# A change to a kernel

A Trainium2 kernel in raw Bass. Each change is traced through the code before it is run; then its result is given, and at the end why.

## The inputs

The reference program's inputs, by name, type and shape:

~~~text
x: float32 [8, 256, 256]
ctx_1024: float32 [8, 256, 256]
mask_BxS2_ff1: float32 [8, 256]
g_xattn: float32 [2]
g_ffn: float32 [2]
L0_ffn_Wg: float32 [256, 16]
L0_ffn_bg: float32 [16]
L0_ffn_W1: float32 [16, 256, 1024]
L0_ffn_b1: float32 [16, 1024]
L0_ffn_W2: float32 [16, 1024, 256]
L0_ffn_b2: float32 [16, 256]
L1_xattn_wq: float32 [256, 256]
L1_xattn_wk: float32 [256, 256]
L1_xattn_wv: float32 [256, 256]
L1_xattn_ln_gamma: float32 [256]
L1_xattn_ln_beta: float32 [256]
L1_xattn_dense_w: float32 [256, 256]
L1_xattn_dense_b: float32 [256]
L1_ffn_rn_g: float32 [256]
L1_ffn_rn_b: float32 [256]
L1_ffn_router_w: float32 [8, 256]
L1_ffn_router_b: float32 [8]
L1_ffn_ln_g: float32 [8, 256]
L1_ffn_ln_b: float32 [8, 256]
L1_ffn_w1: float32 [8, 256, 1024]
L1_ffn_b1: float32 [8, 1024]
L1_ffn_w2: float32 [8, 1024, 256]
L1_ffn_b2: float32 [8, 256]
~~~

## The kernel

This version passes the check below. Parts that the changes do not touch are left out, as marked.

~~~python
from contextlib import ExitStack
import numpy as np
import concourse.bass as bass
from concourse import mybir
F32, BF16, I32, U32 = mybir.dt.float32, mybir.dt.bfloat16, mybir.dt.int32, mybir.dt.uint32
ACT = mybir.ActivationFunctionType
ALU = mybir.AluOpType
AX = mybir.AxisListType
P = 128
B, S, D = 8, 256, 256
NT = B * S // P
H, DH = 16, 16
HU = 8
NU = 2 * B
# ... lines 15 to 19 left out
class Unit:
    def __init__(self, c, reg=None):
        self.c, self.reg = c, reg
    def __add__(self, d):
        return Unit(self.c + d, self.reg)
    def __sub__(self, d):
        return Unit(self.c - d, self.reg)
    def times(self, a, b=0):
        return a * self.c + b if self.reg is None else self.reg * (4 * a) + (a * self.c + b)
    def over4(self, a, b=0):
        return a * (self.c // 4) + b if self.reg is None else self.reg * a + (a * (self.c // 4) + b)
    def tile(self):
        return 2 * (self.c // 2) if self.reg is None else self.reg * 4 + 2 * (self.c // 2)
    def turn(self, m, a):
        k = a * (self.c // m + 1)
        return k if self.reg is None else self.reg * (a * (4 // m)) + k
    def mod(self, m):
        return self.c % m
    def valid(self):
        return self.reg is not None or 0 <= self.c < NU
    def prepared(self):
        return self.reg is not None or 0 <= self.c <= NU
# ... lines 42 to 50 left out
def over_units(e, step, first=-2, last=NU + 2):
    for n in range(first, LOOP_FROM):
# ... lines 53 to 56 left out
    for n in range(LOOP_FROM + 4 * LOOPS, last + 1):
        step(Unit(n))
def attention(nc, top, a, K):
    x_sb, ctx_sb, gates, identf = K["x"], K["ctx"], K["gates"], K["identf"]
    x, ctx_in, g_x, g_f = a["x"], a["ctx_1024"], a["g_xattn"], a["g_ffn"]
    with ExitStack() as ctx:
        sb = lambda n, s, d: ctx.enter_context(nc.sbuf_tensor("a_" + n, s, d))
        ps = lambda n, s, d: ctx.enter_context(nc.psum_tensor(n, s, d))
        sem = top
        stats, mv, vare, mhalf, rstd, nmr = K["ln"]
# ... lines 67 to 102 left out
        s_xw, s_zr, s_nm = sem("s_xw"), sem("s_zr"), sem("s_nm")
# ... lines 104 to 106 left out
        def _(e):
# ... lines 108 to 110 left out
            load(x_sb, x, 0, s_x)
# ... lines 112 to 114 left out
            for i in range(1, NX):
                load(x_sb, x, i, s_x)
            for i in range(1, NX):
                load(ctx_sb, ctx_in, i, s_cx)
            def step(n):
# ... lines 120 to 125 left out
                if u.prepared():
                    r = u.mod(2)
                    wait(e, s_p3, u.times(2, 2))
                    if u.reg is not None or u.c >= 2:
# ... lines 130 to 134 left out
                if u.prepared():
                    wait(e, s_s2, (u - 4).times(4, 4))
                    cnt = 48 * (u.c // 2 + 1) if u.reg is None else u.reg * 96 + 48 * (u.c // 2 + 1)
# ... lines 138 to 144 left out
            over_units(e, step, -2, NU)
            e.wait_ge(s_q6[NU % 4], 96 * (NU // 4 + 1))
# ... lines 147 to 149 left out
        def _(e):
# ... lines 151 to 156 left out
            e.memset(x_sb[:, NT:, :], 0.0).then_inc(s_cst, 1)
# ... lines 158 to 189 left out
            def step(n):
                if n.reg is None and n.c == 1:
                    for i in range(1, NX):
                        e.wait_ge(s_cx[i], 16)
                first = n.reg is None and n.c < 0
                if first:
# ... lines 196 to 210 left out
                if u.prepared():
                    r = u.mod(2)
                    pr = parts[:, r]
                    wait(e, s_r1, u.times(1, 1))
                    e.tensor_copy(pr[:, 2:4, :].rearrange("p s t -> p (s t)"), res[:]).then_inc(s_p2, 1)
                    wait(e, s_p2, u.times(1, 1))
                    e.tensor_tensor(pr[:, 4, :], res[:, 0:S], pr[:, 2, :], ALU.subtract).then_inc(s_p3, 1)
                    e.tensor_tensor(pr[:, 1, :], res[:, S:2 * S], pr[:, 3, :], ALU.subtract).then_inc(s_p3, 1)
                if (n + 2).prepared() and not first:
                    copy_ctx(n + 3)
                if n.valid():
                    r = n.mod(4)
                    wait(e, s_pv, (n - 4).times(2, 3))
                    e.tensor_copy(v32[:, r, :, :, 0:DH].rearrange("p c h d -> p c h d"),
                                  ctx_sb[:, bass.ds(n.tile(), 2), P * n.mod(2):P * n.mod(2) + P].rearrange(
                                      "p c (h d) -> p c h d", d=DH)).then_inc(s_v, 1)
# ... lines 227 to 232 stand in the diff
            e.memset(K["onesf"][:], 1.0).then_inc(s_zr, 1)
            e.wait_ge(s_zr, 4)
            e.affine_select(out=K["tri"][:], in_=K["tri"][:], compare_op=ALU.is_gt, fill=0.0, base=0,
                            pattern=[[1, P]], channel_multiplier=-1).then_inc(s_zr, 1)
            e.wait_ge(s_zr, 5)
        @block.scalar
        def _(e):
            def normalise(n):
                wait(e, s_tt, (n - 2).times(1, 1))
                for c in range(2):
                    t = n.tile() + c
                    e.activation(qn[:, n.mod(2), c:c + 1, :], x_sb[:, bass.ds(t, 1), P * n.mod(2):P * n.mod(2) + P],
                                 ACT.Identity, bias=nmr[:, bass.ds(t, 1)], scale=rstd[:, bass.ds(t, 1)]).then_inc(s_qn, 1)
            def evac(m, g):
                k = m.times(2, g + 1)
                wait(e, s_pv, k)
# ... lines 249 to 255 left out
            def step(n):
                m, u = n - 2, n + 2
                first = n.reg is None and n.c < 0
                if first:
# ... lines 260 to 264 left out
                if u.prepared():
                    wait(e, s_tt, u.times(1, 1))
                    if u.reg is not None or u.c >= 2:
                        v = u - 2
                        cnt = 48 * (v.c // 2 + 1) if v.reg is None else v.reg * 96 + 48 * (v.c // 2 + 1)
# ... lines 270 to 272 left out
                if (n - 1).valid():
                    w = n - 1
                    wait(e, s_mt, w.times(1, 1))
                    if w.reg is not None or w.c >= 2:
# ... lines 277 to 285 left out
                if n.reg is None and n.c == 1:
                    e.wait_ge(s_nm, 4)
                if u.prepared() and not first:
# ... lines 289 to 297 left out
        def _(e):
# ... lines 299 to 302 left out
            def statistics(g):
                sl = slice(4 * g, 4 * g + 4)
                e.wait_ge(s_x[g], 16)
                for t in range(4 * g, 4 * g + 4):
                    e.bn_stats(stats[:, t, :], x_sb[:, t, :]).then_inc(s_dv, 1)
# ... lines 308 to 314 left out
            def norm(m, g):
# ... lines 316 to 318 left out
                e.reciprocal(rz[:], tr[:, :, :, DH]).then_inc(s_xw, 1)
                wait(e, s_xw, m.times(4, 2 * g + 1))
# ... lines 321 to 327 left out
                xs = x_sb[:, bass.ds(m.tile(), 2), c0:c0 + 4 * DH]
                e.tensor_tensor(xs, xs, on[:], ALU.add).then_inc(s_xw, 1)
# ... lines 330 to 338 left out
            def step(n):
# ... lines 340 to 342 left out
                if n.valid():
                    heads(n, 0, 3)
                if u.prepared():
                    wait(e, s_p1, u.times(1, 1))
                    wait(e, s_p3, (u - 1).times(2, 2))
                    e.tensor_tensor(res[:].rearrange("p (s t) -> p s t", s=2), M[:].rearrange("p (s t) -> p s t", s=2),
                                    parts[:, u.mod(2), 0:6:5, :], ALU.subtract).then_inc(s_r1, 1)
                if n.valid():
                    heads(n, 3, 4)
                if (m - 1).valid():
                    norm(m - 1, 1)
                if n.valid():
                    heads(n, 4, 8)
                if n.reg is None and n.c <= 0:
                    statistics(n.c + 3)
                if n.reg is None and n.c <= 1:
# ... lines 359 to 365 stand in the diff
            def split_transposes(u):
                wait(e, s_qn, u.times(2, 2))
                wait(e, s_cu, u.times(1, 1))
                wait(e, s_mte, (u - 4).times(1, 1))
                wait(e, s_r1, u.times(1, 0))
                for s, src in ((0, qn), (1, cu)):
                    for c in range(2):
                        i = e.transpose(M[:, S * s + P * c:S * s + P * c + P], src[:, u.mod(2), c, :], identf[:])
                i.then_inc(s_tt, 1)
            def max_transposes(m):
                wait(e, s_mp, m.times(4, 4))
                wait(e, s_r1, (m + 3).times(1, 1) if (m + 3).prepared() else NU + 1)
                for c in range(2):
                    i = e.transpose(MT[:, c, :], mp[:, m.mod(2), c].rearrange("p f h -> p (f h)"), ident[:])
                i.then_inc(s_mt, 1)
            def pass1(n, h):
# ... lines 382 to 392 left out
            def pass2(m, u):
                r = m.mod(4)
                if u == 0:
                    wait(e, s_m[r], m.over4(16, 16))
                    if m.reg is None and m.c == 0:
# ... lines 398 to 445 left out
    def __init__(self, e, sem, count=0):
        self.e, self.sem, self.count = e, sem, count
# ... lines 448 to 453 left out
E0, CAP = 16, P
E1 = 8
TOK = B * S
PAIRS = 2 * TOK // P
SLOTS = PAIRS + E1 - 1
SKIP = 1 << 16
def clear_rows(e, table, K):
    for i in range(table.shape[0] // 1024):
        e.dma_start(table[i * 1024:(i + 1) * 1024, :].rearrange("(p c) d -> p (c d)", p=P), K["zeros"][:]
                    ).then_inc(K["s_zero"], 16)
        K["n_zero"] += 16
GT = 4
def layer_norm_rows(sem, name, x_sb, out_sb, tmp, twice=False, eps=1e-5, before=None):
    stats, mv, vare, mhalf, rstd, nmr = tmp
    s_st, s_var, s_rs, s_nm, s_out = (sem(name + n) for n in ("_stats", "_var", "_rstd", "_nmr", "_out"))
    groups, powers = NT // GT, 2 if twice else 1
# ... lines 470 to 477 stand in the diff
                for t in tiles:
                    ready = before(e, t)
                e.wait_ge(*ready)
            for t in tiles:
                e.bn_stats(stats[:, t, :], x_sb[:, t, :]).then_inc(s_st, 1)
            done[0] += GT
            e.wait_ge(s_st, done[0])
            for t in tiles:
                e.bn_aggr(mv[:, t, :], stats[:, t, :]).then_inc(s_st, 1)
            done[0] += GT
            e.wait_ge(s_st, done[0])
            e.tensor_scalar(vare[:, cols(g)], mv[:, cols(g), 1], eps, None, ALU.add).then_inc(s_var, 1)
        def again(g):
            e.wait_ge(s_rs, order.index((g, 0)) + 1)
            for other in (rstd[:, cols(g)], rstd[:, cols(g)]):
                e.tensor_tensor(mv[:, cols(g), 1], mv[:, cols(g), 1], other, ALU.mult).then_inc(s_st, 1)
                done[0] += 1
                e.wait_ge(s_st, done[0])
            e.tensor_scalar(vare[:, cols(g)], mv[:, cols(g), 1], eps, None, ALU.add).then_inc(s_var, 1)
        def shift(g):
            e.wait_ge(s_rs, order.index((g, powers - 1)) + 1)
            if twice:
                e.tensor_tensor(rstd[:, cols(g)], rstd[:, cols(g)], stats[:, cols(g), 0], ALU.mult).then_inc(s_st, 1)
# ... lines 501 to 507 stand in the diff
                again(i - 1)
            if 0 <= i - powers < groups:
                shift(i - powers)
    def pool(e):
        for i, (g, second) in enumerate(order):
            e.wait_ge(s_var, i + 1)
            e.tensor_tensor(stats[:, cols(g), 0] if second else rstd[:, cols(g)], vare[:, cols(g)], mhalf[:, cols(g)],
                            ALU.pow).then_inc(s_rs, 1)
    def act(e, t):
        e.wait_ge(s_nm, t // GT + 1)
        e.activation(out_sb[:, t, :], x_sb[:, t, :], ACT.Identity, bias=nmr[:, t:t + 1], scale=rstd[:, t:t + 1]
                     ).then_inc(s_out, 1)
    def act_ahead(e, t):
        ahead = 6
        for u in range(ahead if t == 0 else 0):
            act(e, u)
        if t + ahead < NT:
            act(e, t + ahead)
    return dve, pool, act_ahead, s_out
def first_max(c, e, lg, ne, mx, w, wm, oh, iw):
    sh = [P, NT, ne]
    c(e.tensor_reduce(mx, lg, axis=AX.X, op=ALU.max))
    c(e.tensor_tensor(w, lg, mx.unsqueeze(2).to_broadcast(sh), ALU.is_equal))
    c(e.tensor_tensor(w, w, iw, ALU.mult))
    c(e.tensor_reduce(wm, w, axis=AX.X, op=ALU.max))
# ... lines 533 to 541 left out
def expert_tiles(nc, sem, pre, K, tiles, rows_dram, y_dram, table, func, cols, affine, load, load_small, then=None):
    w1, w2, s_w1, s_w2, ready = K["w1"], K["w2"], K["s_w1"], K["s_w2"], K["w_ready"]
    WR = len(s_w1)
    with ExitStack() as ctx:
        sb = lambda n, s, d: ctx.enter_context(nc.sbuf_tensor(pre + n, s, d))
        ps = lambda n, s, d: ctx.enter_context(nc.psum_tensor(pre + n, s, d))
        rows = sb("rows", [P, 4, D], F32)
# ... lines 549 to 563 left out
        def has(n):
            return n.reg is not None or 0 <= n.c < tiles
        def each(e, step, first, last):
            for n in range(first, 3):
# ... lines 568 to 571 left out
            for n in range(3 + 4 * loops, last + 1):
                step(Unit(n))
        with nc.Block() as block:
            @block.sync
            def _(e):
# ... lines 577 to 582 left out
                def weights(n, second):
                    if has(n) and (n.reg is not None or n.c >= ready):
                        if second:
# ... lines 586 to 596 left out
                if then is not None:
# ... lines 598 to 601 left out
            def _(e):
                def turn_rows(n):
                    wait(e, s_rw[n.mod(4)], n.over4(16, 16))
                    wait(e, s_te, (n - 2).times(1, 1))
                    for k in range(2):
                        i = e.transpose(T[n.mod(2)][:, P * k:P * k + P], rows[:, n.mod(4), P * k:P * k + P], K["identf"][:])
# ... lines 608 to 639 left out
            def _(e):
# ... lines 641 to 651 left out
                if then is not None:
                    then.store(e)
            @block.vector
            def _(e):
# ... lines 656 to 688 left out
                if then is not None:
                    then.add(e)
            @block.gpsimd
            def _(e):
                def fetch(n):
# ... lines 694 to 696 left out
                    e.indirect_dma_start(rows[:, r], None, rows_dram, bass.IndirectOffsetOnAxis(ap=idx[:, r, 0:1], axis=0),
# ... lines 698 to 712 left out
class AddRows:
    def __init__(self, ctx, nc, sem, y_dram, weights, x_sb, out):
        self.y_dram, self.weights, self.x_sb, self.out = y_dram, weights, x_sb, out
# ... lines 716 to 725 left out
    def add(self, e):
        n = len(self.weights)
        for t in range(NT):
            if t % 2 == 0:
                e.wait_ge(self.s_g[t // 2], 16 * n)
            for k in range(n):
                if k:
                    e.wait_ge(self.s_c, t * n + k)
                e.scalar_tensor_tensor(self.x_sb[:, t, :], self.yg[:, k, t, :], self.weights[k][:, t:t + 1],
                                       self.x_sb[:, t, :], ALU.mult, ALU.add).then_inc(self.s_c, 1)
    def store(self, e):
        for t in range(0, NT, 2):
            e.wait_ge(self.s_c, (t + 2) * len(self.weights))
            e.dma_start(self.out.rearrange("b (c p) d -> p (b c) d", p=P)[:, t:t + 2, :], self.x_sb[:, t:t + 2, :]
# ... lines 740 to 744 left out
def store_rows(e, rows_dram, src, s_ln, s):
    for g in range(NT // GT):
        e.wait_ge(s_ln, GT * g + GT)
        e.dma_start(rows_dram.rearrange("(t p) d -> p t d", p=P)[:, GT * g:GT * g + GT, :], src[:, GT * g:GT * g + GT, :]
# ... lines 749 to 752 left out
def list_scaled(e, rhs, part, token_tile, s):
    if part is not None:
# ... lines 755 to 758 left out
def list_products(e, lists, oh_pos, rhs, first, last):
    for t in range(NT):
        i = e.matmul(lists, oh_pos[:, t, :], rhs[:, t].rearrange("p a n -> p (a n)"), start=(first and t == 0),
                     stop=(last and t == NT - 1))
    return i
def list_table(c, e, table, lists, n, f, ii):
    used, part, tile = (lists[:, n * i:n * i + n] for i in range(3))
    c(e.tensor_copy(f[:, 0, :], part))
    c(e.scalar_tensor_tensor(f[:, 0, :], tile, float(P), f[:, 0, :], ALU.mult, ALU.add))
    c(e.scalar_tensor_tensor(f[:, 1, :], used, -float(SKIP), f[:, 0, :], ALU.mult, ALU.add))
    c(e.tensor_scalar(table[:, :, 1], f[:, 1, :], float(SKIP), None, ALU.add))
    c(e.tensor_copy(ii, f[:, 0, :]))
    c(e.tensor_scalar(table[:, :, 0], ii, TOK - 1, None, ALU.bitwise_and))
def switch_layer(nc, sem, a, K):
    x_sb, gates = K["x"], K["gates"]
    with ExitStack() as ctx:
        sb = lambda n, s, d: ctx.enter_context(nc.sbuf_tensor("b_" + n, s, d))
        gk = K["gk0"]
        table = sb("table", [P, E0, 2], I32)
        b1T = sb("b1T", [P, E0 * NJ], F32)
        s_par, s_b1, s_rt, s_sc, s_sd = (sem("b_" + n) for n in ("par", "b1", "rt", "sc", "scaled"))
# ... lines 780 to 786 stand in the diff
            xT = sb2("xT", [P, 4, 2, 2, P], F32)
            lg, w, iw, ex = (sb2(n, [P, NT, E0], F32) for n in ("lg", "w", "iw", "ex"))
            oh = sb2("oh", [P, NT, E0], BF16)
            place = sb2("place", [P, P], F32)
            part, ttile = sb2("part", [P, NT], F32), sb2("ttile", [P, NT], F32)
            ohp = sb2("ohp", [P, NT, P], BF16)
            rhs = sb2("rhs", [P, NT, 3, E0], BF16)
            lf = sb2("lf", [P, 2, E0], F32)
            li = sb2("li", [P, E0], I32)
            t1 = sb2("t1", [P, 8, NT], F32)
            T = [ps2(f"T{i}", [P, 2, 2, P], F32) for i in range(4)]
            L = ps2("L", [P, 512], F32)
# ... lines 799 to 805 stand in the diff
            with nc.Block() as block:
                @block.sync
                def _(e):
                    e.dma_start(wg[:], a["L0_ffn_Wg"].rearrange("(k p) e -> p k e", p=P)).then_inc(s_par, 16)
                    e.dma_start(bg[:], a["L0_ffn_bg"].rearrange("(o n) -> o n", o=1).to_broadcast([P, E0])).then_inc(s_par, 16)
                    e.dma_start(b1r[:], a["L0_ffn_b1"].rearrange("e (j i) -> (e j) i", i=P)).then_inc(s_par, 16)
                    store_rows(e, K["rows"], xn, s_ln, s_sc)
                    for n in range(K["w_ready"]):
                        load_w0(e, a, Unit(n), 0, K["w1"][:, n], K["s_w1"][n])
                        load_w0(e, a, Unit(n), 1, K["w2"][:, n], K["s_w2"][n])
                    e.wait_ge(s_sc, 16 * (NT // GT))
                    e.wait_ge(K["s_zero"], K["n_zero"])
                @block.gpsimd
                def _(e):
# ... lines 820 to 826 stand in the diff
                def _(e):
                    def logits(u):
                        e.wait_ge(s_te, u + 1)
                        for t in range(2):
                            for k in range(2):
                                i = e.matmul(Lv[:, 2 * u + t, :], xT[:, u % 4, t, k, :], wg[:, k, :], start=(k == 0), stop=(k == 1))
                        i.then_inc(s_l, 1)
                    e.wait_ge(s_par, 48)
                    for u in range(NT // 2):
                        e.wait_ge(s_ln, 2 * u + 2)
                        wait(e, s_te, u - 3)
                        for t in range(2):
                            for k in range(2):
                                i = e.transpose(T[u % 4][:, t, k, :], xn[:, 2 * u + t, P * k:P * k + P], K["identf"][:])
                        i.then_inc(s_t, 1)
                        if u >= 2:
# ... lines 843 to 845 left out
                    e.transpose(T[0][:, 0, 0, :], b1r[:], K["identf"][:]).then_inc(s_b1, 1)
                    e.wait_ge(s_r2, AT_OH)
                    prefix_counts(e, Cv, oh, E0, K["tri"], K["onesb"]).then_inc(s_cn, 1)
                    e.wait_ge(s_rt, 2)
                    e.wait_ge(s_sd, 2)
                    list_products(e, L[:, 256:256 + 3 * E0], ohp, rhs, True, True).then_inc(s_cn, 1)
                @block.scalar
                def _(e):
                    for t in range(NT):
                        ln_act(e, t)
                    e.wait_ge(s_b1, 1)
                    e.activation(b1T[:], T[0][:, 0, 0, :], ACT.Copy).then_inc(s_b1, 1)
                    e.wait_ge(s_r2, AT_EX)
                    e.activation(ex[:], ex[:], ACT.Exp).then_inc(s_ex, 1)
                    e.wait_ge(s_io, 4)
                    e.wait_ge(s_rt, 1)
# ... lines 862 to 868 stand in the diff
                        e.tensor_copy(xT[:, u % 4], T[u % 4][:]).then_inc(s_te, 1)
                    e.wait_ge(s_l, NT // 2)
                    e.wait_ge(s_io, N_IO)
                    e.wait_ge(s_par, N_PAR)
                    c = Chain(e, s_r2)
                    mx, wm, pos, keep, sl, g, se = (t1[:, i, :] for i in range(7))
                    c(e.tensor_tensor(lg[:], Lv, bg[:].unsqueeze(1).to_broadcast([P, NT, E0]), ALU.add))
                    first_max(c, e, lg[:], E0, mx, w[:], wm, oh[:], iw[:])
                    assert c.count == AT_OH
                    c(e.tensor_tensor(ex[:], lg[:], mx.unsqueeze(2).to_broadcast([P, NT, E0]), ALU.subtract))
                    assert c.count == AT_EX
                    e.wait_ge(s_cn, 1)
                    c(e.tensor_tensor(w[:], Cv, oh[:], ALU.mult))
                    c(e.tensor_reduce(pos, w[:], axis=AX.X, op=ALU.add))
                    c(e.tensor_scalar(keep, pos, float(CAP), None, ALU.is_lt))
                    r = Chain(e, s_rt)
# ... lines 885 to 892 left out
        def load(e, n, second, dst, s, free):
            free()
            load_w0(e, a, n, second, dst, s)
# ... lines 896 to 898 left out
        expert_tiles(nc, sem, "e0_", K, E0, K["rows"], K["y0"], table, ACT.Relu, NJ, False, load, load_small)
def load_w0(e, a, n, second, dst, s):
    if second:
# ... lines 902 to 905 left out
def linear_attention(nc, sem, a, K):
    x_sb, ctx_sb, gates = K["x"], K["ctx"], K["gates"]
# ... lines 908 to 910 left out
    with ExitStack() as ctx:
        sb = lambda n, s, d=F32: ctx.enter_context(nc.sbuf_tensor("c_" + n, s, d))
# ... lines 913 to 919 left out
        xn = sb("xn", [P, NT, D])
        xT = sb("xT", [P, 2, 2, 2, P])
        qkv = sb("qkv", [P, NT, W3 + 2])
        tmp = sb("tmp", [P, 2, W3])
# ... lines 924 to 937 left out
        mv2 = sb("mv2", [P, 2, 2])
# ... lines 939 to 947 left out
        s_y0, s_add = [sem(f"c_y0{i}") for i in range(NT // GT)], sem("c_add")
        def add_expert(e, t):
            e.wait_ge(s_y0[t // GT], 16)
            e.scalar_tensor_tensor(x_sb[:, t, :], y0[:, t, :], K["gk0"][:, t:t + 1], x_sb[:, t, :], ALU.mult, ALU.add
                                   ).then_inc(s_add, 1)
            return s_add, t + 1
        ln_dve, ln_pool, ln_act, s_ln = layer_norm_rows(sem, "c_ln", x_sb, xn, K["ln"], before=add_expert)
        (s_t, s_tx, s_p, s_sq, s_bn, s_ap, s_af, s_dv) = (sem("c_" + n) for n in ("t", "tx", "p", "sq", "bn", "ap", "af", "dv"))
        s_fin, s_qv, s_gw, s_rl, s_mk = (sem("c_" + n) for n in ("fin", "qv", "gw", "rl", "mk"))
        s_kv, s_bd, s_qt, s_qe, s_at, s_an, s_ot, s_oe, s_dd, s_db, s_d2, s_s2 = (
# ... lines 958 to 1025 left out
        def attend_scalar(e, last_tiles):
            for t in range(NT + LAG + 2):
# ... lines 1028 to 1039 left out
                if 0 <= u < NT:
                    e.wait_ge(s_d2, 4 * u + 2)
                    e.activation(rs2[:, u % 2], mv2[:, u % 2, 1:2], ACT.Sqrt, bias=epsc[:]).then_inc(s_s2, 1)
        def attend_vector(e, last_tile):
# ... lines 1044 to 1059 left out
                    i = e.tensor_tensor(att[:, t % 4, P * h:P * h + P].rearrange("p (h d) -> p h d", d=DH),
                                        AT[r][:, h, 0:P].rearrange("p (h d) -> p h d", d=DH),
                                        zr[:, r, h, :].unsqueeze(2).to_broadcast([P, HU, DH]), ALU.mult)
                i.then_inc(s_an, 1)
            def dense_stats(t):
                e.wait_ge(s_dd, t + 1)
                e.bn_stats(st2[:, t % 2, :], DN[t % 2][:, 0:D]).then_inc(s_d2, 1)
                e.wait_ge(s_d2, 4 * t + 1)
                e.bn_aggr(mv2[:, t % 2, :], st2[:, t % 2, :]).then_inc(s_d2, 1)
            def dense_norm(t):
                r = t % 2
                e.wait_ge(s_d2, 4 * t + 2)
                e.scalar_tensor_tensor(dn[:, r], DN[r][:, 0:D], mv2[:, r, 0:1], gamg[:], ALU.subtract, ALU.mult).then_inc(s_db, 1)
                e.wait_ge(s_s2, t + 1)
                e.reciprocal(rs2[:, r], rs2[:, r]).then_inc(s_d2, 1)
                e.wait_ge(s_d2, 4 * t + 3)
# ... lines 1076 to 1081 stand in the diff
            for t in range(NT + LAG + 2):
                if t % 2 == 0 and t // 2 + 1 < B:
                    block_diag(t // 2 + 1)
                if 0 <= t - 1 < NT:
                    divide(t - 1)
                if 0 <= t - LAG - 2 < NT:
                    dense_stats(t - LAG - 2)
                    dense_norm(t - LAG - 2)
        with nc.Block() as block:
            @block.sync
            def _(e):
                for g in range(NT // GT):
                    e.dma_start(y0[:, GT * g:GT * g + GT, :], K["y0"].rearrange("(t p) d -> p t d", p=P)[:, GT * g:GT * g + GT, :]
                                ).then_inc(s_y0[g], 16)
                for i, n in enumerate(("wq", "wk", "wv")):
                    e.dma_start(wqkv[:, :, D * i:D * i + D], a["L1_xattn_" + n].rearrange("(k p) n -> p k n", p=P)).then_inc(s_w, 16)
# ... lines 1098 to 1105 left out
            def _(e):
# ... lines 1107 to 1110 left out
                                  pattern=[[-DH, HU]], channel_multiplier=1))
                c(e.affine_select(out=headm[:], in_=headm[:], compare_op=ALU.is_ge, fill=0.0, base=DH - 1,
                                  pattern=[[DH, HU]], channel_multiplier=-1))
                c(e.tensor_copy(mask[:, 0:P].rearrange("p (h d) -> p h d", d=DH), headm[:].unsqueeze(2).to_broadcast([P, HU, DH])))
                c(e.tensor_copy(mask[:, P:HW], headm[:]))
                c(e.memset(qkv[:, :, 2 * D + P:2 * D + P + 1], 1.0))
                c(e.memset(qkv[:, :, W3 + 1:W3 + 2], 1.0))
                ln_pool(e)
                e.wait_ge(s_w, 16 * 8)
                e.wait_ge(s_gw, 2)
                for t in range(NT):
                    r = t % 2
                    q = tmp[:, r, 0:D]
                    e.wait_ge(s_ap, t + 1)
                    c2 = Chain(e, s_af, 3 * t)
                    c2(e.tensor_tensor(q, q, gam[:], ALU.mult))
# ... lines 1127 to 1132 stand in the diff
                    r = t % 2
                    e.wait_ge(s_tx, t + 1)
                    wait(e, s_ap, t - 1)
                    wait(e, s_qv, 4 * (t - 2) + 2)
                    for k in range(2):
                        e.matmul(PQ[r][:, 0:D], xT[:, r, 0, k, :], wqkv[:, k, 0:D], start=(k == 0), stop=(k == 1))
                    for k in range(2):
                        i = e.matmul(PK[r][:], xT[:, r, 1, k, :], wqkv[:, k, D:W3], start=(k == 0), stop=(k == 1))
                    i.then_inc(s_p, 1)
                e.wait_ge(s_w, 16 * 8)
                for t in range(NT):
                    r = t % 2
                    e.wait_ge(s_ln, t + 1)
                    wait(e, s_tx, t - 1)
                    for k in range(2):
                        e.transpose(TX[r][:, k, :], xn[:, t, P * k:P * k + P], K["identf"][:])
# ... lines 1149 to 1156 left out
            def _(e):
# ... lines 1158 to 1167 left out
                def apply(t):
# ... lines 1169 to 1171 left out
                    e.activation(tmp[:, r, 0:D], PQ[r][:, 0:D], ACT.Identity, bias=nr3[:, r, 0:1], scale=rs3[:, r, 0:1]).then_inc(s_ap, 1)
                def masked(t):
# ... lines 1174 to 1176 left out
                    e.activation(qkv[:, t, 2 * D:2 * D + 2 * (P + 1)].rearrange("p (h w) -> p h w", w=P + 1)[:, :, 0:P],
                                 tmp[:, r, 2 * D:W3].rearrange("p (h w) -> p h w", w=P), ACT.Copy, scale=em[:, t:t + 1]).then_inc(s_fin, 1)
                for t in range(NT):
                    ln_act(e, t)
# ... lines 1181 to 1191 left out
            def _(e):
                ln_dve(e)
                e.wait_ge(s_w, 16 * 8)
                e.wait_ge(s_cc, 8)
                def stats_of(t):
                    r = t % 2
                    e.wait_ge(s_p, t + 1)
                    for i, src in enumerate((PQ[r][:, 0:D], PK[r][:, 0:D], PK[r][:, D:2 * D])):
# ... lines 1200 to 1203 left out
                def scaled(t):
# ... lines 1205 to 1209 left out
                    e.scalar_tensor_tensor(tmp[:, r, D:2 * D], PK[r][:, 0:D], mv3[:, r, 1, 0:1], gam[:], ALU.subtract, ALU.mult).then_inc(s_qv, 1)
                    e.wait_ge(s_dv, 2 * t + 1)
                    e.scalar_tensor_tensor(nr3[:, r, :], mv3[:, r, :, 0], -1.0, rs3[:, r, :], ALU.mult, ALU.mult).then_inc(s_dv, 1)
                    e.scalar_tensor_tensor(tmp[:, r, 2 * D:W3], PK[r][:, D:2 * D], mv3[:, r, 2, 0:1], gam[:], ALU.subtract, ALU.mult).then_inc(s_qv, 1)
                def shifted(t):
                    r = t % 2
                    for i, n in ((1, 1), (2, 2)):
                        e.wait_ge(s_qv, 4 * t + n)
                        e.scalar_tensor_tensor(tmp[:, r, D * i:D * i + D], tmp[:, r, D * i:D * i + D], rs3[:, r, i:i + 1],
                                               bet[:], ALU.mult, ALU.add).then_inc(s_qv, 1)
                def rectified(t):
                    e.wait_ge(s_af, 3 * t + 2)
                    e.wait_ge(s_qv, 4 * t + 4)
                    e.tensor_scalar(qkv[:, t, 0:2 * D], tmp[:, t % 2, 0:2 * D], 0.0, EPS_K, ALU.max, ALU.add).then_inc(s_rl, 1)
# ... lines 1224 to 1234 left out
def top2_layer(nc, sem, a, K, out):
    x_sb, gates = K["x"], K["gates"]
    N_COL = NJ + 4
    R_B1, R_G, R_B, R_W, R_RG, R_RB, R_END = 0, 64, 80, 96, 112, 114, 116
    with ExitStack() as ctx:
        sb = lambda n, s, d=F32: ctx.enter_context(nc.sbuf_tensor("d_" + n, s, d))
# ... lines 1241 to 1244 left out
        s_par, s_rt, s_sc, s_et = sem("d_par"), sem("d_rt"), sem("d_sc"), sem("d_et")
        s_sd = [sem("d_scaled_act"), sem("d_scaled_pool")]
        def entry(e, n, k, top):
            return e.value_load(etab[0:1, k, bass.ds(n.times(1), 1)], min_val=0, max_val=top)
        def load(e, n, second, dst, s, free):
            x, new = entry(e, n, 0, E1 - 1), entry(e, n, 1, 1)
            if second:
                src = a["L1_ffn_w2"].rearrange("e (j p) d -> p (e j) d", p=P)[:, bass.ds(x * NJ, NJ), :]
            else:
                src = a["L1_ffn_w1"].rearrange("e (k p) f -> p (e k) f", p=P)[:, bass.ds(x * 2, 2), :]
            free()
            e.dma_start(dst, src, **({} if n.reg is None and n.c < 2 else {"cond": new})).then_inc(s, 16)
        def load_small(e, n, col, s_col, b2, s_b2):
            x = entry(e, n, 0, E1 - 1)
            e.dma_start(col, par[:, bass.ds(x, 1), :]).then_inc(s_col, 16)
            e.dma_start(b2, a["L1_ffn_b2"][bass.ds(x, 1), :].to_broadcast([P, D])).then_inc(s_b2, 16)
# ... lines 1261 to 1267 stand in the diff
            xT = sb2("xT", [P, 4, 2, 2, P])
            lg, w, iw, cb, oh2f = (sb2(n, [P, NT, E1]) for n in ("lg", "w", "iw", "cb", "oh2f"))
            oh = [sb2(f"oh{i}", [P, NT, E1]) for i in range(2)]
            both = sb2("both", [P, NT, E1], BF16)
            asum = sb2("asum", [P, E1], BF16)
            t1 = sb2("t1", [P, 8, NT])
            t8 = sb2("t8", [P, 6, E1])
            i8 = sb2("i8", [P, 2, E1], I32)
            HALF = (SLOTS + 1) // 2
            sf = sb2("sf", [P, 2 * HALF, E1])
            sg = sb2("sg", [P, SLOTS, E1])
            es = sb2("es", [P, 2, SLOTS])
            place = sb2("place", [P, P])
            part, ttile = sb2("part", [P, NT]), [sb2(f"ttile{i}", [P, NT]) for i in range(2)]
            si = sb2("si", [P, 2, NT], I32)
            stl, spos = sb2("stl", [P, 2, NT]), sb2("spos", [P, 2, NT])
            ohp = [sb2(f"ohp{i}", [P, NT, P], BF16) for i in range(2)]
            rhs = [sb2(f"rhs{i}", [P, NT, 3, SLOTS], BF16) for i in range(2)]
            lf = sb2("lf", [P, 2, SLOTS])
            li = sb2("li", [P, SLOTS], I32)
            T = [ps2(f"T{i}", [P, 2, 2, P]) for i in range(4)]
# ... lines 1289 to 1295 stand in the diff
            with nc.Block() as block:
                @block.sync
                def _(e):
                    half = lambda n: a["L1_ffn_" + n].rearrange("e (k i) -> (e k) i", i=P)
                    e.dma_start(raw[R_B1:R_G, :], a["L1_ffn_b1"].rearrange("e (j i) -> (e j) i", i=P)).then_inc(s_par, 16)
                    e.dma_start(raw[R_G:R_B, :], half("ln_g")).then_inc(s_par, 16)
                    e.dma_start(raw[R_B:R_W, :], half("ln_b")).then_inc(s_par, 16)
                    e.dma_start(raw[R_W:R_RG, :], half("router_w")).then_inc(s_par, 16)
                    e.dma_start(raw[R_RG:R_RB, :], a["L1_ffn_rn_g"].rearrange("(k i) -> k i", i=P)).then_inc(s_par, 16)
                    e.dma_start(raw[R_RB:R_END, :], a["L1_ffn_rn_b"].rearrange("(k i) -> k i", i=P)).then_inc(s_par, 16)
                    e.dma_start(rb[:], a["L1_ffn_router_b"].rearrange("(o n) -> o n", o=1).to_broadcast([P, E1])).then_inc(s_par, 16)
                    store_rows(e, K["rows"], z, s_ln, s_sc)
                    e.wait_ge(s_et, 1)
                    for n in range(2):
                        load(e, Unit(n), 0, K["w1"][:, n], K["s_w1"][n], lambda: None)
                        load(e, Unit(n), 1, K["w2"][:, n], K["s_w2"][n], lambda: None)
                    e.wait_ge(s_sc, 16 * (NT // GT))
                @block.gpsimd
                def _(e):
                    e.iota(iw[:], pattern=[[0, NT], [-1, E1]], base=E1, channel_multiplier=0,
                           allow_small_or_imprecise_dtypes=True).then_inc(s_io, 1)
                    number_rows(e, place, part, ttile[0], 0, s_io)
                    e.iota(ttile[1][:], pattern=[[1, NT]], base=NT, channel_multiplier=0,
# ... lines 1319 to 1325 stand in the diff
                @block.tensor
                def _(e):
                    def logits(u):
                        e.wait_ge(s_te, u + 1)
                        for t in range(2):
                            for k in range(2):
                                i = e.matmul(Lv[:, 2 * u + t, :], xT[:, u % 4, t, k, :], colT[:, R_W + k:R_RG:2], start=(k == 0), stop=(k == 1))
                        i.then_inc(s_l, 1)
                    e.wait_ge(s_par, 16 * 7)
                    e.transpose(G[:, 0:R_END], raw[:], K["identf"][0:R_END, 0:R_END]).then_inc(s_cl, 1)
                    e.wait_ge(s_cl, 2)
                    for u in range(NT // 2):
                        e.wait_ge(s_ln, 2 * u + 2)
                        wait(e, s_te, u - 3)
                        for t in range(2):
                            for k in range(2):
                                i = e.transpose(T[u % 4][:, t, k, :], z[:, 2 * u + t, P * k:P * k + P], K["identf"][:])
# ... lines 1343 to 1352 left out
                        for q in range(2):
                            e.wait_ge(s_sd[q], k + 1)
                        i = list_products(e, L[:, 256:256 + 3 * SLOTS], ohp[k], rhs[k], k == 0, k == 1)
                    i.then_inc(s_cn, 1)
                @block.scalar
                def _(e):
                    e.wait_ge(s_cl, 1)
                    e.activation(colT[:], G[:, 0:R_END], ACT.Copy).then_inc(s_cl, 1)
                    e.wait_ge(s_cl, 2)
                    for t in range(NT):
                        ln_act(e, t)
                    e.wait_ge(s_r2, AT_DIFF)
                    e.activation(t1[:, 5, :], t1[:, 4, :], ACT.Exp).then_inc(s_ex, 1)
                    e.wait_ge(s_io, 6)
                    for k in range(2):
                        e.wait_ge(s_rt, 2 * k + 1)
# ... lines 1369 to 1375 stand in the diff
                    for u in range(NT // 2):
                        e.wait_ge(s_t, u + 1)
                        wait(e, s_l, u - 3)
                        for k in range(2):
                            i = e.tensor_scalar(xT[:, u % 4, :, k, :], T[u % 4][:, :, k, :], colT[:, R_RG + k:R_RG + k + 1],
                                                colT[:, R_RB + k:R_RB + k + 1], ALU.mult, ALU.add)
                        i.then_inc(s_te, 1)
                    e.wait_ge(s_l, NT // 2)
                    e.wait_ge(s_io, N_IO)
                    e.wait_ge(s_par, N_PAR)
                    c = Chain(e, s_r2)
                    m1, m2, wm, s1, dif, ed, pp = (t1[:, i, :] for i in range(7))
                    tf, endt, base, one8 = (t8[:, i, :] for i in range(4))
                    sh = [P, NT, E1]
                    c(e.tensor_tensor(lg[:], Lv, rb[:].unsqueeze(1).to_broadcast([P, NT, E1]), ALU.add))
                    first_max(c, e, lg[:], E1, m1, w[:], wm, oh[0][:], iw[:])
# ... lines 1392 to 1435 left out
        expert_tiles(nc, sem, "e1_", K, SLOTS, K["rows"], K["y1"], table, ACT.Gelu, N_COL, True, load, load_small,
                     AddRows(ctx, nc, sem, K["y1"], gk, x_sb, out))
# ... lines 1438 to 1445 left out
class Phase:
# ... lines 1447 to 1453 left out
    def __exit__(self, *error):
        if error[0] is None:
            self.nc.clear_and_free_semaphores(self.held)
            self.nc.all_engine_barrier()
def program(nc, a, out):
    with ExitStack() as ctx:
        sb = lambda n, s, d: ctx.enter_context(nc.sbuf_tensor(n, s, d))
        sem = lambda n: ctx.enter_context(nc.semaphore(n))
        K = {"x": sb("x_sb", [P, NT + 2, D], F32), "ctx": sb("ctx_sb", [P, NT + 2, D], F32),
             "gates": sb("gates", [P, 8], F32)}
        for q in (mybir.EngineType.Pool, mybir.EngineType.SP):
            TICKS[q] = ctx.enter_context(nc.semaphore(f"tick_{len(TICKS)}"))
        K["identf"] = sb("identf", [P, P], F32)
        K["onesf"] = sb("onesf", [1, P], F32)
        K["onesb"] = sb("onesb", [P, P], BF16)
        K["tri"] = sb("tri", [P, P], BF16)
        K["ln"] = (sb("stats", [P, NT, 6], F32), sb("mv", [P, NT, 2], F32), sb("vare", [P, NT], F32),
                   sb("mhalf", [P, NT], F32), sb("rstd", [P, NT + 2], F32),
                   sb("nmr", [P, NT + 2], F32))
        K["gk0"] = sb("gk0", [P, NT], F32)
        K["rows"] = nc.dram_tensor("rows", [TOK, D], F32, kind="Internal").ap()
        K["y0"] = nc.dram_tensor("y0", [TOK, D], F32, kind="Internal").ap()
        K["y1"] = nc.dram_tensor("y1", [2 * TOK, D], F32, kind="Internal").ap()
# ... lines 1477 to 1482 stand in the diff
                attention(nc, phase, a, K)
            with Phase(nc) as phase:
                switch_layer(nc, phase, a, K)
        with Phase(nc) as sem:
            linear_attention(nc, sem, a, K)
        with Phase(nc) as sem, expert_weights(nc, sem, "w1_", K, 2):
            top2_layer(nc, sem, a, K, out)
NAMES = ["x", "ctx_1024", "mask_BxS2_ff1", "g_xattn", "g_ffn", "L0_ffn_Wg", "L0_ffn_bg", "L0_ffn_W1", "L0_ffn_b1",
         "L0_ffn_W2", "L0_ffn_b2", "L1_xattn_wq", "L1_xattn_wk", "L1_xattn_wv", "L1_xattn_ln_gamma",
         "L1_xattn_ln_beta", "L1_xattn_dense_w", "L1_xattn_dense_b", "L1_ffn_rn_g", "L1_ffn_rn_b",
         "L1_ffn_router_w", "L1_ffn_router_b", "L1_ffn_ln_g", "L1_ffn_ln_b", "L1_ffn_w1", "L1_ffn_b1",
         "L1_ffn_w2", "L1_ffn_b2"]
def kernel(**inputs):
    import concourse.bacc as bacc
    from concourse.bass_utils import run_bass_kernel_spmd as run
    nc = bacc.Bacc("TRN2", target_bir_lowering=False, num_devices=1)
# ... lines 1499 to 1504 left out
~~~

## The check

Each version is built for the chip and then run in the instruction-level simulator with its race detector on. The run must end, and the outputs must be finite and agree with the reference within bounds. A version can fail by a data race, a semaphore race, a deadlock, NaN or inf, wrong values, a read of memory that it has not written, or a refusal by the build. The simulator fills memory that was never written with NaN and refuses most reads of bytes that still belong to an earlier tile.

## Change 1, to the kernel above

~~~diff
--- before.py
+++ after.py
@@ -227,6 +227,7 @@
                 if n.reg is None and n.c <= 0:
                     rsqrt(n.c + 3)
             over_units(e, step, -2, NU)
+            K["ln_b"][0][1](e)
             e.memset(K["zeros"][:], 0.0).then_inc(s_zr, 1)
             e.memset(K["onesb"][:], 1.0).then_inc(s_zr, 1)
             e.memset(K["tri"][:], 1.0).then_inc(s_zr, 1)
@@ -359,7 +360,12 @@
                     e.memset(k6[KR:KM, n.c + 2].rearrange("p h t -> p (h t)").bitcast(F32), BF16_ONES).then_inc(s_ones, 1)
                 if n.reg is None and n.c == 2:
                     e.wait_ge(s_tg, 2)
+                if n.reg is None and 15 <= n.c <= 17:
+                    e.wait_ge(s_xw, 4 * (n.c - 3))
+                    K["ln_b"][0][0](e, n.c - 15, n.c - 15)
             over_units(e, step)
+            e.wait_ge(s_xw, 4 * NU)
+            K["ln_b"][0][0](e, 3, 3)
         @block.tensor
         def _(e):
             e.wait_ge(s_cst, 18)
@@ -470,8 +476,8 @@
     order = [(g, 0) for g in range(groups)] if not twice else (
         [(0, 0)] + [v for g in range(1, groups) for v in ((g, 0), (g - 1, 1))] + [(groups - 1, 1)])
     cols = lambda g: slice(GT * g, GT * g + GT)
-    def dve(e):
-        done = [0]
+    done = [0]
+    def dve(e, first=0, last=groups + powers - 1):
         def measure(g):
             tiles = range(GT * g, GT * g + GT)
             if before is not None:
@@ -501,7 +507,7 @@
                 done[0] += 1
                 e.wait_ge(s_st, done[0])
             e.scalar_tensor_tensor(nmr[:, cols(g)], mv[:, cols(g), 0], -1.0, rstd[:, cols(g)], ALU.mult, ALU.mult).then_inc(s_nm, 1)
-        for i in range(groups + powers):
+        for i in range(first, last + 1):
             if i < groups:
                 measure(i)
             if twice and 0 <= i - 1 < groups:
@@ -780,7 +786,6 @@
         with ExitStack() as c2:
             sb2 = lambda n, s, d: c2.enter_context(nc.sbuf_tensor("b_" + n, s, d))
             ps2 = lambda n, s, d: c2.enter_context(nc.psum_tensor("b_" + n, s, d))
-            xn = sb2("xn", [P, NT, D], F32)
             wg = sb2("wg", [P, 2, E0], F32)
             bg = sb2("bg", [P, E0], F32)
             b1r = sb2("b1r", [P, P], F32)
@@ -799,7 +804,7 @@
             C = ps2("C", [P, 512], F32)
             Lv = L[:, 0:NT * E0].rearrange("p (t e) -> p t e", e=E0)
             Cv = C[:, 0:NT * E0].rearrange("p (t e) -> p t e", e=E0)
-            ln_dve, ln_pool, ln_act, s_ln = layer_norm_rows(sem, "b_ln", x_sb, xn, K["ln"])
+            (ln_dve, _, ln_act, s_ln), xn = K["ln_b"]
             s_t, s_te, s_l, s_cn, s_ex, s_r2, s_io = (sem("b_" + n) for n in ("t", "te", "l", "cn", "ex", "r2", "io"))
             N_PAR, N_IO = 48, 4
             AT_OH, AT_EX = 6, 7
@@ -820,7 +825,6 @@
                     e.iota(iw[:], pattern=[[0, NT], [-1, E0]], base=E0, channel_multiplier=0,
                            allow_small_or_imprecise_dtypes=True).then_inc(s_io, 1)
                     number_rows(e, place, part, ttile, 0, s_io)
-                    ln_pool(e)
                     e.wait_ge(s_rt, 1)
                     list_scaled(e, rhs, None, ttile, s_sd)
                 @block.tensor
@@ -862,7 +866,7 @@
                     list_scaled(e, rhs, part, None, s_sd)
                 @block.vector
                 def _(e):
-                    ln_dve(e)
+                    ln_dve(e, 4)
                     for u in range(NT // 2):
                         e.wait_ge(s_t, u + 1)
                         wait(e, s_l, u - 3)
@@ -1076,6 +1080,9 @@
                 e.wait_ge(s_db, t + 1)
                 e.wait_ge(s_af, 3 * NT)
                 e.scalar_tensor_tensor(x_sb[:, t, :], dn[:, r], rs2[:, r], x_sb[:, t, :], ALU.mult, ALU.add).then_inc(s_d2, 1)
+                if t % GT == GT - 1:
+                    e.wait_ge(s_d2, 4 * t + 4)
+                    K["ln_d"][0][0](e, t // GT, t // GT)
             s_z = sem("c2_z")
             block_diag(0)
             last_tile()
@@ -1127,6 +1134,7 @@
                     c2(e.tensor_tensor(q, q, bet[:], ALU.add))
                     e.wait_ge(s_ln, t + 1)
                     c2(e.tensor_tensor(x_sb[:, t, :], x_sb[:, t, :], betg[:], ALU.add))
+                K["ln_d"][0][1](e)
             @block.tensor
             def _(e):
                 def proj(t):
@@ -1261,7 +1269,6 @@
         with ExitStack() as c2:
             sb2 = lambda n, s, d=F32: c2.enter_context(nc.sbuf_tensor("d_" + n, s, d))
             ps2 = lambda n, s, d=F32: c2.enter_context(nc.psum_tensor("d_" + n, s, d))
-            z = sb2("z", [P, NT, D])
             raw = sb2("raw", [R_END, P])
             colT = sb2("colT", [P, R_END])
             rb = sb2("rb", [P, E1])
@@ -1289,7 +1296,7 @@
             L, C, G = ps2("L", [P, 512]), ps2("C", [P, 512]), ps2("G", [P, 512])
             Lv = L[:, 0:NT * E1].rearrange("p (t e) -> p t e", e=E1)
             Cv = C[:, 0:NT * E1].rearrange("p (t e) -> p t e", e=E1)
-            ln_dve, ln_pool, ln_act, s_ln = layer_norm_rows(sem, "d_ln", x_sb, z, K["ln"], twice=True)
+            (ln_dve, _, ln_act, s_ln), z = K["ln_d"]
             s_t, s_te, s_l, s_cn, s_ex, s_r2, s_io, s_cl = (sem("d_" + n) for n in ("t", "te", "l", "cn", "ex", "r2", "io", "cl"))
             N_PAR, N_IO = 16 * 7, 6
             AT_BOTH, AT_DIFF = 15, 16
@@ -1319,7 +1326,6 @@
                            allow_small_or_imprecise_dtypes=True).then_inc(s_io, 1)
                     e.iota(sf[:], pattern=[[1, HALF], [HALF, 2], [0, E1]], base=0, channel_multiplier=0,
                            allow_small_or_imprecise_dtypes=True).then_inc(s_io, 1)
-                    ln_pool(e)
                     for k in range(2):
                         e.wait_ge(s_rt, 2 * k + 1)
                         list_scaled(e, rhs[k], None, ttile[k], s_sd[1])
@@ -1369,7 +1375,7 @@
                         list_scaled(e, rhs[k], part, None, s_sd[0])
                 @block.vector
                 def _(e):
-                    ln_dve(e)
+                    ln_dve(e, 4)
                     e.wait_ge(s_cl, 2)
                     for dst, r0, n in ((0, R_B1, NJ), (NJ, R_G, 2), (NJ + 2, R_B, 2)):
                         e.tensor_copy(par[:, :, dst:dst + n], colT[:, r0:r0 + n * E1].rearrange("p (e n) -> p e n", n=n)).then_inc(s_cl, 1)
@@ -1477,6 +1483,11 @@
         K["s_zero"] = sem("s_zero")
         K["n_zero"] = 0
         K["zeros"] = sb("zeros", [P, 2048], F32)
+        tmp = (sb("stats2", [P, NT, 6], F32), sb("mv2", [P, NT, 2], F32), sb("vare2", [P, NT], F32), K["ln"][3],
+               sb("rstd2", [P, NT], F32), sb("nmr2", [P, NT], F32))
+        rows = sb("rows_sb", [P, NT, D], F32)
+        K["ln_b"] = layer_norm_rows(sem, "b_ln", K["x"], rows, tmp), rows
+        K["ln_d"] = layer_norm_rows(sem, "d_ln", K["x"], rows, tmp, twice=True), rows
         with expert_weights(nc, sem, "w0_", K, 4):
             K["w_ready"] = 4
             with Phase(nc) as phase:
~~~

### Trace

1. The diff, hunk by hunk.
- Attention, gpsimd: the `pool` function of `ln_b` runs after `over_units`, before the memsets on `s_zr`.
- Attention, vector: steps 15, 16 and 17 call `dve` of `ln_b` for i = 0, 1, 2, and i = 3 follows the loop, each behind a wait on `s_xw`.
- `layer_norm_rows`: `done` moves out of `dve`, which gains `first` and `last`.
- Switch layer: `xn` and its norm come from `K["ln_b"]`, `ln_pool(e)` goes, and `ln_dve(e, 4)` remains.
- Linear attention, vector: `dense_norm` calls `dve` of `ln_d` for i = t // GT when t % 4 is 3.
- Linear attention, gpsimd: `K["ln_d"][0][1](e)` follows the tile loop.
- Top-2 layer: `z` and its norm come from `K["ln_d"]`, `ln_pool(e)` goes, `ln_dve(e, 4)` remains.
- Program: `stats2`, `mv2`, `vare2`, `rstd2`, `nmr2`, `rows_sb` and ten semaphores are created for the whole program.

2. Constants. NT = 8·256/128 = 16 and GT = 4, so `groups` = 4. `powers` is 1 for `ln_b` and 2 for `ln_d`. The default `last` is therefore 4 for `ln_b` and 5 for `ln_d`, and `range(first, last + 1)` with defaults gives the old trip counts 5 and 6.

3. Do the attention hooks read finished rows? A unit adds 4 to `s_xw`: `norm` waits `m.times(4, 2 * g + 1)` after its reciprocal and adds one more with the `xs` write, for g = 0 and 1. Group 0 is tiles 0 to 3, which are units 0 to 3, needing 16. The waits are 48 for group 0, 52 for group 1 (needs 32), 56 for group 2 (needs 48) and 64 for group 3 (needs 64). All four cover their group.

4. Can the vector engine reach those waits? If m is n - 2, as in the scalar step (the vector definition is left out), at n = 15 `norm(m - 1, 1)` has finished unit 12, giving at least 52 against 48. After n = 18 unit 15 is done and `s_xw` is 64. The hooks need `n.reg is None`; looped steps treat u as always prepared, so the loop cannot run beyond the prepared units, and 15 to 17 fall in the static tail. These waits are met by increments issued earlier on the same queue.

5. Does `pool` of `ln_b` end inside attention? `order` is [(0,0),(1,0),(2,0),(3,0)]. Its waits are `s_var` 1, 2, 3, 4. The vector calls i = 0, 1, 2, 3 each run `measure(i)`, giving exactly four `s_var` increments. `shift(0)` runs at i = 1 and waits `s_rs` 1; `shift(2)` runs at i = 3 and waits 3. The gpsimd queue reaches `pool` after its step 16; its printed wait at n = 15, `s_pv` with `(n - 4).times(2, 3)` = 25, concerns unit 12, which precedes the hooks on the vector queue. The remaining gpsimd waits are in left-out lines. The switch layer's `ln_dve(e, 4)` then runs only i = 4: no `measure`, `shift(3)` with `s_rs` 4, already produced. That split is balanced.

6. Does `done` survive the split? The list is one per `layer_norm_rows` call and continues 4, 8, 12, 16 … over separate calls, matching `s_st`, which belongs to the program's `sem` and is not in a `Phase`'s held list. `rstd2` and `nmr2` have 16 columns and `cols(3)` ends at 16. No out-of-range index appears.

7. New operands. `pow` on gpsimd uses SBUF tensors only: `vare2`, `mhalf`, `rstd2` and, for the second powers of `ln_d`, `stats2`. The Trainium skill's PSUM page forbids GpSimd only PSUM operands, so this is legal there. `mhalf` is the old tensor `K["ln"][3]`, already used by the earlier norm. `rows_sb` is written by `act` before `store_rows` or the transposes read it, through `s_ln`.

8. Space. `rows_sb` adds 16 KiB per partition where `xn` and `z` used to be local, and the statistics add under 1 KiB. The attention total cannot be formed, since its tensors are left out.

9. Linear attention, rows: `dense_stats` and `dense_norm` for tile t add to `s_d2` through `bn_stats`, `bn_aggr`, `reciprocal` and the final `x_sb` write, four per tile. At t = 3 the wait is 4·3 + 4 = 16, at t = 15 it is 64. The earlier gpsimd addition of `betg` is covered by `e.wait_ge(s_af, 3 * NT)`. The rows measured are final.

10. Does `pool` of `ln_d` end inside linear attention? Here `order` has eight entries: (0,0), (1,0), (0,1), (2,0), (1,1), (3,0), (2,1), (3,1). `pool` waits `s_var` 1 through 8 in turn. The vector calls there are only i = 0, 1, 2, 3:
- i = 0: `measure(0)`, `s_var` 1.
- i = 1: `measure(1)`, 2; `again(0)` after `s_rs` 1, 3.
- i = 2: `measure(2)`, 4; `again(1)` after `s_rs` 2, 5; `shift(0)` waits `s_rs` 3.
- i = 3: `measure(3)`, 6; `again(2)` after `s_rs` 4, 7; `shift(1)` waits `s_rs` 5.
The total is 7. The eighth increment belongs to `again(3)`, which the line `if twice and 0 <= i - 1 < groups` runs at i = 4.

11. Who issues i = 4? Only `ln_dve(e, 4)` in `top2_layer`, in a later block and a later `Phase`. The gpsimd queue in linear attention sits at `e.wait_ge(s_var, 8)` with `s_var` at 7. Between the two lies `Phase.__exit__`, with `self.nc.all_engine_barrier()`: the vector engine cannot pass it before gpsimd arrives, and gpsimd cannot arrive before the vector engine runs i = 4. No other printed or added call supplies the increment.

12. Could the split still work as it did for `ln_b`? There, four `s_var` increments all came from `measure`, so i = 3 sufficed. With `twice=True` the last one comes from `again`, one trip later. The cycle does not depend on the schedule.

13. Ranking: the attention and switch-layer parts close on the printed lines, with left-out gpsimd waits and the unformed SBUF total as small residual doubts. The linear-attention cycle holds on every schedule: gpsimd waits for `s_var` 8 and the vector engine waits at the phase barrier. The forecast is a hang.

Verdict before the run: it deadlocks (chance of passing: 3 in 100).

### Result

The version deadlocked.

~~~text
DeadlockException: Deadlock detected!
simulate(): machine quiescent with 6 timeline(s) still parked — deadlock:
  Core 0: PL waits for DVE, DVE waits for PL.
  The program has branches, so an instruction said to be still to come may never run.
  Core 0: PL is stuck at I-4459 (TensorTensor, kernel.py:520): d_ln_var (Sem109) is 7 and must be >= 8. DVE I-6601 (TensorScalarPtr, kernel.py:502) would add 1, but comes 6 instructions after I-6254, where DVE is stuck.
  Core 0: DVE is stuck at I-6254 (EventSemaphore, just after kernel.py:509): barrier_Pool_Activation_PE_DVE_SP_release (Sem97) is 0 and must be >= 1. PL I-6259 (EventSemaphore, just before kernel.py:1462) would add 4, but comes 4 instructions after I-4459, where PL is stuck; 4 more instructions would add to it.
  Core 0: SP is stuck at I-6256 (EventSemaphore, just after kernel.py:1028): barrier_Pool_Activation_PE_DVE_SP_release (Sem97) is 0 and must be >= 1. PL I-6259 (EventSemaphore, just before kernel.py:1462) would add 4, but comes 4 instructions after I-4459, where PL is stuck; 4 more instructions would add to it.
  Core 0: PE is stuck at I-6252 (EventSemaphore, just after kernel.py:1006): barrier_Pool_Activation_PE_DVE_SP_release (Sem97) is 0 and must be >= 1. PL I-6259 (EventSemaphore, just before kernel.py:1462) would add 4, but comes 4 instructions after I-4459, where PL is stuck; 4 more instructions would add to it.
  ... the rest is left out
~~~

## Trying a fix

Step 11, on step 10's count: PL waits at `d_ln_var` 7 for 8, and DVE I-6601, due after the barrier, would supply it from `again(3)`. The repair runs trip i = 4 before the barrier and starts `top2_layer` at 5, so that no trip repeats. `ln_b` needs no mending.

~~~diff
--- before.py
+++ after.py
@@ -1083,5 +1083,5 @@
                 if t % GT == GT - 1:
                     e.wait_ge(s_d2, 4 * t + 4)
-                    K["ln_d"][0][0](e, t // GT, t // GT)
+                    K["ln_d"][0][0](e, t // GT, t // GT + (t == NT - 1))
             s_z = sem("c2_z")
             block_diag(0)
@@ -1376,5 +1376,5 @@
                 @block.vector
                 def _(e):
-                    ln_dve(e, 4)
+                    ln_dve(e, 5)
                     e.wait_ge(s_cl, 2)
                     for dst, r0, n in ((0, R_B1, NJ), (NJ, R_G, 2), (NJ + 2, R_B, 2)):
~~~

At t = 15 trips 3 and 4 run: `again(3)` waits `s_rs` 6 and gives `s_var` 8, and `shift(2)` waits `s_rs` 7; both waits rest on increments already issued. `pool` then ends before the barrier. Trip 5 leaves `shift(3)` with `s_rs` 8, and `s_nm` still reaches 4. No memory is added. The remaining risk is a race or wrong value in the top-2 layer, which the stopped run never reached; the printed lines show none. Chance of passing: 88 in 100.

The patched version passed the check.

The run confirms that the split with trips 0 to 4 in linear attention and trip 5 in `top2_layer` passes the check; the patched version was not run on a chip. The patch cures the fault and keeps every part of the change. It moves `again(3)` and `shift(2)` to before the barrier, where the vector engine now waits for `s_rs` 6 and 7; `shift(3)` stays in the top-2 block.

## Why change 1 failed

The rule is from the code and the message: where two engines both join a barrier, a wait of one before it cannot depend on an increment that the other issues only after it. Before the change, `ln_dve` and `ln_pool` stood in the same block of `top2_layer`, so no barrier came between them. A chip would hang too: the Trainium skill's page on debugging hangs names an unsatisfiable set of semaphore waits as a cause.

The trace in hindsight. Steps 10 and 11 decided it. The barrier is named less exactly: step 11 names `self.nc.all_engine_barrier()`, which is line 1463 of the changed file, and step 13 has the vector engine wait there. The message puts the release just before kernel.py:1462, the line `self.nc.clear_and_free_semaphores(self.held)`, so the engines stand at an earlier barrier over the same five engines. The cycle is the same. Step 5 rested on left-out gpsimd waits, and step 4 on a left-out definition of m in the vector step. The run reached linear attention, so the hooks and `pool` in attention ended without a hang, which settles the doubt about them; the program was built, which settles the SBUF doubt of step 8. The patched version keeps the attention and switch-layer split, and its pass showed no other fault there under the check.

To carry over. When a producer-consumer routine is split across two blocks with a barrier between them, count the increments its producer has issued by the end of each block, those of earlier blocks included, against the highest value its consumer waits for in that block, in both directions where each engine waits for the other, and separately for each mode such as `twice=True`.
